# Dilated-attention softmax: the max subtraction and the exponential sum moved from the Vector engine to the Tensor engine, with a new order of work

A Trainium2 kernel in raw Bass, reviewed for correctness before it was run.

## The reference

~~~python
import numpy as np
import jax
import jax.numpy as jnp
def _softmax(x, axis=-1):
    return jax.nn.softmax(x, axis=axis)
def _gelu(x):
    return jax.nn.gelu(x, approximate=True)
def _silu(x):
    return jax.nn.silu(x)
def _sigmoid(x):
    return jax.nn.sigmoid(x)
def _layernorm(x, axis=-1, eps=1e-05):
    m = jnp.mean(x, axis=axis, keepdims=True)
    v = jnp.var(x, axis=axis, keepdims=True)
    return (x - m) / jnp.sqrt(v + eps)
def _scatter_add(tgt, idx, src, axis=0):
    return tgt.at[idx].add(src)
def _segment_sum(src, seg, n):
    return jax.ops.segment_sum(src, seg, n)
kernel_name = 'mk_conv_preact_d2_conv_nchw512_r4_0ec2b3'
def setup_inputs(seed: int=0):
    np.random.seed(seed)
    _w = jnp.asarray
    def _rec_inputs():
        import jax
        import jax.numpy as jnp
        _gk = jax.random.key(seed)
        x = -0.0003929 + 0.9999 * jax.random.normal(jax.random.fold_in(_gk, 1), (8, 128, 16, 16), jnp.float32)
        return x
    x = _rec_inputs()
    def _L0_conv_setup():
        import jax, jax.numpy as jnp
        import numpy as np
        KERNEL = 3
        DILATIONS = (1, 2, 4, 8)
        NUM_HEADS = 8
        def _unfold3x3(x, dil):
            B, d, H, W = x.shape
            p = dil * (KERNEL - 1) // 2
            xp = jnp.pad(x, ((0, 0), (0, 0), (p, p), (p, p)))
            patches = [xp[:, :, i * dil:i * dil + H, j * dil:j * dil + W] for i in range(KERNEL) for j in range(KERNEL)]
            return jnp.stack(patches, axis=2)
        def _dilate_attention(q, k, v, dil, heads):
            B, d, H, W = q.shape
            hd = d // heads
            scale = hd ** (-0.5)
            N = H * W
            kk = KERNEL * KERNEL
            qh = q.reshape(B, heads, hd, N)
            kp = _unfold3x3(k, dil).reshape(B, heads, hd, kk, N)
            vp = _unfold3x3(v, dil).reshape(B, heads, hd, kk, N)
            attn = jnp.einsum('bhdn,bhdkn->bhnk', qh, kp) * scale
            attn = jax.nn.softmax(attn, axis=-1)
            out = jnp.einsum('bhnk,bhdkn->bnhd', attn, vp)
            return out.reshape(B, H, W, d)
        key = jax.random.key(seed)
        k1, k2, k3 = jax.random.split(key, 3)
        dim = 128
        B, H, W = (8, 16, 16)
        x = jax.random.normal(k1, (B, dim, H, W), dtype=jnp.float32)
        w_qkv = jax.random.normal(k2, (3 * dim, dim), dtype=jnp.float32) * dim ** (-0.5)
        w_gate = jax.random.normal(k3, (len(DILATIONS), dim), dtype=jnp.float32) * dim ** (-0.5)
        b_gate = jnp.zeros((len(DILATIONS),), dtype=jnp.float32)
        return {'x': x, 'w_qkv': w_qkv, 'w_gate': w_gate, 'b_gate': b_gate}
    _L0_conv_all = _L0_conv_setup()
    _L0_conv_in = {k: v for k, v in _L0_conv_all.items() if k in ('w_qkv', 'w_gate', 'b_gate')}
    del _L0_conv_all
    def _L1_conv_setup():
        import jax, jax.numpy as jnp
        import numpy as np
        INC = 128
        OUC = 128
        DIM_1H = 32
        NUM_HS = INC // DIM_1H
        key = jax.random.key(seed)
        k1, k2, k3, k4, k5 = jax.random.split(key, 5)
        embedx = jax.random.normal(k1, (16, INC, 16, 16), dtype=jnp.float32)
        W_qkv = jax.random.normal(k2, (OUC, INC), dtype=jnp.float32) * INC ** (-0.5)
        b_qkv = jax.random.normal(k3, (OUC,), dtype=jnp.float32) * 0.02
        W_proj = jax.random.normal(k4, (OUC, INC), dtype=jnp.float32) * INC ** (-0.5)
        b_proj = jax.random.normal(k5, (OUC,), dtype=jnp.float32) * 0.02
        return {'embedx': embedx, 'W_qkv': W_qkv, 'b_qkv': b_qkv, 'W_proj': W_proj, 'b_proj': b_proj}
    _L1_conv_all = _L1_conv_setup()
    _L1_conv_in = {k: v for k, v in _L1_conv_all.items() if k in ('W_qkv', 'b_qkv', 'W_proj', 'b_proj')}
    del _L1_conv_all
    return {'x': x, 'L0_conv_w_qkv': _L0_conv_in['w_qkv'], 'L0_conv_w_gate': _L0_conv_in['w_gate'], 'L0_conv_b_gate': _L0_conv_in['b_gate'], 'L1_conv_W_qkv': _L1_conv_in['W_qkv'], 'L1_conv_b_qkv': _L1_conv_in['b_qkv'], 'L1_conv_W_proj': _L1_conv_in['W_proj'], 'L1_conv_b_proj': _L1_conv_in['b_proj']}
def reference(x, L0_conv_w_qkv, L0_conv_w_gate, L0_conv_b_gate, L1_conv_W_qkv, L1_conv_b_qkv, L1_conv_W_proj, L1_conv_b_proj):
    import jax
    import jax.numpy as jnp
    def _L0_conv_ref(x, w_qkv, w_gate, b_gate):
        import jax, jax.numpy as jnp
        import numpy as np
        KERNEL = 3
        DILATIONS = (1, 2, 4, 8)
        NUM_HEADS = 8
        def _unfold3x3(x, dil):
            B, d, H, W = x.shape
            p = dil * (KERNEL - 1) // 2
            xp = jnp.pad(x, ((0, 0), (0, 0), (p, p), (p, p)))
            patches = [xp[:, :, i * dil:i * dil + H, j * dil:j * dil + W] for i in range(KERNEL) for j in range(KERNEL)]
            return jnp.stack(patches, axis=2)
        def _dilate_attention(q, k, v, dil, heads):
            B, d, H, W = q.shape
            hd = d // heads
            scale = hd ** (-0.5)
            N = H * W
            kk = KERNEL * KERNEL
            qh = q.reshape(B, heads, hd, N)
            kp = _unfold3x3(k, dil).reshape(B, heads, hd, kk, N)
            vp = _unfold3x3(v, dil).reshape(B, heads, hd, kk, N)
            attn = jnp.einsum('bhdn,bhdkn->bhnk', qh, kp) * scale
            attn = jax.nn.softmax(attn, axis=-1)
            out = jnp.einsum('bhnk,bhdkn->bnhd', attn, vp)
            return out.reshape(B, H, W, d)
        B, C, H, W = x.shape
        nd = len(DILATIONS)
        bd = C // nd
        hpb = NUM_HEADS // nd
        qkv = jnp.einsum('bchw,oc->bohw', x, w_qkv)
        qkv = qkv.reshape(B, 3, nd, bd, H, W)
        outs = []
        for i, dil in enumerate(DILATIONS):
            q, k, v = (qkv[:, 0, i], qkv[:, 1, i], qkv[:, 2, i])
            o = _dilate_attention(q, k, v, dil, hpb)
            outs.append(jnp.transpose(o, (0, 3, 1, 2)))
        pooled = x.mean(axis=(2, 3))
        gate = jax.nn.softmax(pooled @ w_gate.T + b_gate, axis=-1)
        out = jnp.concatenate([outs[i] * gate[:, i][:, None, None, None] for i in range(nd)], axis=1)
        return out
    def _L1_conv_ref(embedx, W_qkv, b_qkv, W_proj, b_proj):
        import jax, jax.numpy as jnp
        import numpy as np
        INC = 128
        OUC = 128
        DIM_1H = 32
        NUM_HS = INC // DIM_1H
        b, c, h, w = embedx.shape
        hw = h * w
        p = jnp.einsum('oc,bchw->bohw', W_qkv, embedx) + b_qkv[None, :, None, None]
        ph = p.reshape(b, NUM_HS, DIM_1H, hw)
        q = ph
        k = ph
        v = ph
        scale = hw ** (-0.5)
        att = jnp.einsum('bhdn,bhen->bhde', q, k) * scale
        att = jax.nn.softmax(att, axis=-1)
        out = jnp.einsum('bhde,bhen->bhdn', att, v).reshape(b, c, h, w)
        out = jnp.einsum('oc,bchw->bohw', W_proj, out) + b_proj[None, :, None, None]
        return out
    def _gn(v, G=32, eps=1e-05):
        B_, C_, H_, W_ = v.shape
        g = v.reshape(B_, G, C_ // G, H_, W_)
        m = jnp.mean(g, axis=(2, 3, 4), keepdims=True)
        s = jnp.var(g, axis=(2, 3, 4), keepdims=True)
        return ((g - m) / jnp.sqrt(s + eps)).reshape(v.shape)
    def _ln_c(v, eps=1e-06):
        m = jnp.mean(v, axis=1, keepdims=True)
        s = jnp.var(v, axis=1, keepdims=True)
        return (v - m) / jnp.sqrt(s + eps)
    def _ln_t(v, eps=1e-05):
        m = jnp.mean(v, axis=-1, keepdims=True)
        s = jnp.var(v, axis=-1, keepdims=True)
        return (v - m) / jnp.sqrt(s + eps)
    def _to_tokens(v):
        B_, C_, H_, W_ = v.shape
        return v.reshape(B_, C_, H_ * W_).transpose(0, 2, 1)
    def _from_tokens(t, like):
        B_, C_, H_, W_ = like.shape
        return t.transpose(0, 2, 1).reshape(B_, C_, H_, W_)
    x = x + _L0_conv_ref(_gn(x), L0_conv_w_qkv, L0_conv_w_gate, L0_conv_b_gate)
    x = x + _L1_conv_ref(_gn(x), L1_conv_W_qkv, L1_conv_b_qkv, L1_conv_W_proj, L1_conv_b_proj)
    return x
_drawn_inputs = setup_inputs
def setup_inputs(seed=0):
    import zlib
    import numpy as np
    out = dict(_drawn_inputs(seed))
    spreads = {'L0_conv_b_gate': (0.0, 0.543)}
    factors = {'L0_conv_w_gate': 8.0, 'L1_conv_b_qkv': 4.119, 'L1_conv_b_proj': 3.984}
    for name, (base, spread) in spreads.items():
        noise = np.random.default_rng([zlib.crc32(name.encode()), seed]).standard_normal(out[name].shape)
        drawn = base * np.exp(spread * noise) if base else spread * noise
        out[name] = jnp.asarray(drawn.astype(out[name].dtype))
    for name, factor in factors.items():
        out[name] = (out[name] * factor).astype(out[name].dtype)
    return out
~~~

## The kernel before

This version passed the check below.

Parts that the change does not touch are left out, as marked.

~~~python
from contextlib import ExitStack
import concourse.bass as bass
from concourse import mybir
P = 128
B, H, W = 8, 16, 16
N = H * W
DIL = (1, 2, 4, 8)
ND = len(DIL)
CD = P // ND
HEADS = 2
HD = CD // HEADS
KK = 9
PHASES = 2
SLOTS = B // PHASES
QP = N // 4
QR = H // 4
GC = 4
H1 = 4
HD1 = P // H1
PAD = [d if d < 4 else 0 for d in DIL]
ROWS = [H + 2 * p for p in PAD]
EPS = 1e-5
SCALE0 = float(HD) ** -0.5
SCALE1 = float(N) ** -0.5
CENTRE_FIRST = (1, 0, 2)
GB = 2
GROUPS = B // GB
NORM_ON_ACT = (4, 6, 1, 3, 5, 7)
NORM_ON_DVE = (2, 3)
POOL_SUMS = (ND, 2)
RSQRT_AFTER = ((1, 0, 4), (1, 1, 0))
F32 = mybir.dt.float32
ALU = mybir.AluOpType
ACT = mybir.ActivationFunctionType
AX = mybir.AxisListType
W_QKV, W_GATE, W_1T, W_PT, W_B1, W_BP, W_BG, W_END = 0, 384, 388, 516, 644, 645, 646, 650
C_ID, C_GRP, C_RED, C_BLK, C_DIL, C_END = 0, 128, 256, 384, 512, 516
def columns(d, ci):
    co = (ci - 1) * d
    return max(0, -co), min(W, W - co), co
def pieces(s):
    d = DIL[s]
    if PAD[s]:
        return [(3, 0, 1, 0, 0, 0, d, H)]
    return [(1, 1, 0, 0, 0, 0, 0, H), (2, 0, 2, d, -d, 0, d, H - d)]
def row_offsets(s, j):
    if PAD[s]:
        return 0, 3
    return (0 if QR * j >= DIL[s] else 1), (3 if QR * j + DIL[s] < H else 2)
def additions(s):
    pairs = [(3 * ci + 1, 3 * ci + ri) for ci, ri in ((1, 0), (0, 0), (1, 2), (0, 2), (2, 0))]
    pairs += [(4, 1), (7, 8), (4, 7)]
    after = [None, None, 0, 1, None, 3, 4, 6]
    return [(t, a, f) for (t, a), f in zip(pairs, after)]
ADDS = len(additions(0))
ADD_NEEDS = (1, 2, 2, 2, 3, 3, 3, 3)
def valid_rows(s, ri):
# ... lines 58 to 60 left out
    return max(0, -ro), min(H, H - ro)
def view(t, offset, dims, p0=0, parts=P):
    step = t[:].ap[0][0]
    return bass.AP(t, p0 * step + offset, [[step, parts]] + [list(x) for x in dims if x[1] > 1])
def build(nc, x, wpack, consts, selc, out):
    with ExitStack() as ctx:
        def sb(name, shape, dtype=F32):
            return ctx.enter_context(nc.sbuf_tensor(name, shape, dtype))
        def sem(name):
            return ctx.enter_context(nc.semaphore(name))
        xt = sb("xt", [P, B, N])
        xn = sb("xn", [P, B, N])
        wp = sb("wp", [P, W_END])
        cs = sb("cs", [P, C_END])
        sel = sb("sel", [P, 2, ND, P])
        q = sb("q", [P, ND, PHASES, N])
        k = [sb(f"k{s}", [P, PHASES, ROWS[s], W]) for s in range(ND)]
        v = [sb(f"v{s}", [P, PHASES, ROWS[s], W]) for s in range(ND)]
        qk = [sb(f"qk{s}", [P, KK, N]) for s in range(ND)]
        pv = [sb(f"pv{s}", [P, KK, N]) for s in range(ND)]
        acc = sb("acc", [P, PHASES, ND, N])
        shifted = sb("shifted", [P, KK, QP])
        expd = sb("expd", [P, KK, QP])
        prob = sb("prob", [P, PHASES, KK, QP])
        smax = sb("smax", [P, QP])
        ssum = sb("ssum", [P, QP])
        srec = sb("srec", [P, QP])
        sums = sb("sums", [P, B, 2])
        sums1 = sb("sums1", [P, B, 2])
        gst = sb("gst", [P, B, 2])
        gsq = sb("gsq", [P, B])
        gvar = sb("gvar", [P, B])
        mhalf = sb("mhalf", [P, B])
        rstd = sb("rstd", [P, B])
        nbias = sb("nbias", [P, B])
        warm = sb("warm", [P, 1])
        pooled = sb("pooled", [P, B])
        pexp = sb("pexp", [P, PHASES, P])
# ... lines 99 to 122 left out
        ps = ctx.enter_context(nc.psum_tensor("ps", [P, 8, 512], F32))
        SC = (4, 6)
        ST = 7
        PROJ_BANKS = (0, 1, 2, 3, 6)
        IDLE_BANK = 5
        BANK = (4, 6, 0, 2)
        Q_IN_PSUM = [(0, s, PHASES - 1) for s in range(2, ND)]
# ... lines 130 to 147 left out
        xn_ready = sem("xn_ready")
        xn_act_ready = sem("xn_act_ready")
        pexp_ready = sem("pexp_ready")
        glog_ready = sem("glog_ready")
        gate_ready = sem("gate_ready")
        gshift_ready = sem("gshift_ready")
        gexp_ready = sem("gexp_ready")
        proj_ready = sem("proj_ready")
        proj_copied = sem("proj_copied")
        q_ready = sem("q_ready")
        qk_ready = sem("qk_ready")
        scores_ready = sem("scores_ready")
        shift_ready = sem("shift_ready")
        exp_ready = sem("exp_ready")
        prob_ready = sem("prob_ready")
        spread_ready = sem("spread_ready")
        pv_ready = sem("pv_ready")
        added = sem("added")
        dve_added = sem("dve_added")
        restored = sem("restored")
        xn1_act_ready = sem("xn1_act_ready")
        xn1_ready = sem("xn1_ready")
        pT_ready = sem("pT_ready")
        pT_copied = sem("pT_copied")
        att_ready = sem("att_ready")
        ashift_ready = sem("ashift_ready")
        aexp_ready = sem("aexp_ready")
# ... lines 175 to 192 left out
        def of_phase(ph):
            return slice(ph, B, PHASES)
        def operands(ph, s, n, target, slot):
            ci, ri = divmod(slot, 3)
            c0, c1, _ = columns(DIL[s], ci)
# ... lines 198 to 221 left out
        def _(pool):
# ... lines 223 to 225 left out
            for s in range(ND):
                if PAD[s]:
                    for t in (k[s], v[s]):
                        for r in (0, PAD[s] + H):
                            last = nc.gpsimd.memset(t[:, :, r:r + PAD[s], :], 0.0)
            last.then_inc(halo_zeroed, 1)
            pool_done = [0]
            def link(ins):
                pool_done[0] += 1
                ins.then_inc(pool_settled, 1)
# ... lines 236 to 260 left out
            for ph in range(PHASES):
                for s in range(POOL_SUMS[ph]):
                    for n, (target, slot, after) in enumerate(additions(s)):
# ... lines 264 to 268 left out
                        o, a, b = operands(ph, s, n, target, slot)
                        nc.gpsimd.tensor_tensor(o, a, b, ALU.add).then_inc(added, 1)
                        if (ph, s, n) in RSQRT_AFTER:
                            g = RSQRT_AFTER.index((ph, s, n))
# ... lines 273 to 277 left out
        def _(act):
            act.dma_start(cs[:, C_GRP:C_GRP + P], consts[:, C_GRP:C_GRP + P]).then_inc(grp_loaded, 16)
            act.wait_ge(cells_set, 1)
            nc.scalar.activation(warm[:], mhalf[:, 0:1], ACT.Exp)
# ... lines 282 to 287 left out
            def load_consts():
                act.dma_start(cs[:, C_ID:C_ID + P], consts[:, C_ID:C_ID + P]).then_inc(c_loaded, 16)
                act.dma_start(cs[:, C_RED:C_END], consts[:, C_RED:C_END]).then_inc(c_loaded, 16)
            def first_norm(b):
                act.wait_ge(nbias_ready, b % PHASES + 1)
                nc.scalar.activation(xn[:, b, :], xt[:, b, :], ACT.Identity, bias=nbias[:, b:b + 1],
                                     scale=rstd[:, b:b + 1]).then_inc(xn_act_ready, 1)
            def copy_tile(n):
                kind, s, ph = tiles[n]
                if n == 0:
                    act.wait_ge(halo_zeroed, 1)
                act.wait_ge(proj_ready, n + 1)
                src = ps[:, PROJ_BANKS[n % len(PROJ_BANKS)], 0:N]
                if kind == 0:
                    nc.scalar.copy(q[:, s, ph, :], src).then_inc(proj_copied, 1)
                else:
                    dst = (k, v)[kind - 1][s][:, ph, PAD[s]:PAD[s] + H, :]
                    nc.scalar.copy(dst, src.rearrange("p (r c) -> p r c", c=W)).then_inc(proj_copied, 1)
            def gate_exp():
                act.wait_ge(gshift_ready, 1)
                nc.scalar.activation(gex[:], gsh[:], ACT.Exp).then_inc(gexp_ready, 1)
            def softmax_exp(ph):
                act.wait_ge(shift_ready, ph + 1)
                if ph:
                    act.wait_ge(prob_ready, ph)
                nc.scalar.activation(expd[:], shifted[:], ACT.Exp, scale=SCALE0).then_inc(exp_ready, 1)
            def squares(g):
                for i in range(GB):
                    b = batch(g, i)
                    act.wait_ge(sum_ready, B + GB * g + i + 1)
                    nc.scalar.activation(pT[:, g, 2 * i:2 * i + 2, :].rearrange("p t n -> p (t n)"), x1[:, b, :],
                                         ACT.Square, accum_out=sums1[:, b, 1:2]).then_inc(square_ready, 1)
            def norm(g, i):
                act.wait_ge(nbias_ready, PHASES + g + 1)
                b = batch(g, i)
                nc.scalar.activation(xn1[:, g, i, :], x1[:, b, :], ACT.Identity, bias=nbias[:, b:b + 1],
                                     scale=rstd[:, b:b + 1]).then_inc(xn1_act_ready, 1)
            def copy_projection(g, i):
                act.wait_ge(p1_ready, GB * g + i + 1)
                nc.scalar.activation(p1[:, g, i, :], ps[:, BANK[g] + i, 0:N], ACT.Identity,
                                     bias=wp[:, W_B1:W_B1 + 1]).then_inc(p1_copied, 1)
            def copy_pT(g, i):
                act.wait_ge(pT_ready, GB * g + i + 1)
                nc.scalar.copy(pT[:, g, 2 * i:2 * i + 2, :].rearrange("p a n -> p (a n)"),
                               ps[:, BANK[g] + i, 0:N]).then_inc(pT_copied, 1)
            def attention_exp(g):
                act.wait_ge(ashift_ready, g + 1)
                nc.scalar.activation(aex[:, g], ash[:, g], ACT.Exp, scale=SCALE1).then_inc(aexp_ready, 1)
            def copy_fused(g, i):
                act.wait_ge(mT_ready, GB * g + i + 1)
                nc.scalar.copy(mT[:, g, i, :], ps[:, BANK[g] + i, 0:P]).then_inc(mT_copied, 1)
            for n in range(8):
                square_sum(n)
# ... lines 341 to 343 left out
                copy_tile(n)
            first_norm(1)
            first_norm(3)
            copy_tile(4)
            load_consts()
            copy_tile(5)
            copy_tile(6)
            first_norm(5)
            first_norm(7)
            for n in range(7, 11):
                copy_tile(n)
            gate_exp()
            for n in range(11, 18):
                copy_tile(n)
            softmax_exp(0)
            for n in range(18, len(tiles)):
                copy_tile(n)
            softmax_exp(1)
            squares(0)
            squares(1)
            for i in range(2):
                norm(0, i)
            for i in range(2):
                norm(1, i)
            for i in range(2):
                copy_projection(0, i)
            copy_projection(1, 0)
            for i in range(2):
# ... lines 372 to 398 left out
        def _(dve):
            settled = [0]
            def link(ins):
                settled[0] += 1
                ins.then_inc(dve_settled, 1)
                dve.wait_ge(dve_settled, settled[0])
            link(nc.vector.memset(signs[:, 0:1], -1.0))
            link(nc.vector.memset(signs[:, 1:2], 1.0))
# ... lines 407 to 409 left out
            def norm_variance(n, bs, bank):
                dve.wait_ge(gstats_ready, n + 1)
                count = len(range(B)[bs])
                link(nc.vector.tensor_tensor(gst[:, bs, :], ps[:, bank, 0:2 * count].rearrange("p (b t) -> p b t", t=2),
                                             view(signs, 0, [[0, count], [1, 2]]), ALU.mult))
                link(nc.vector.tensor_tensor(gsq[:, bs], gst[:, bs, 0], gst[:, bs, 0], ALU.mult))
                nc.vector.scalar_tensor_tensor(out=gvar[:, bs], in0=gst[:, bs, 1], scalar=EPS, in1=gsq[:, bs],
                                               op0=ALU.add, op1=ALU.subtract).then_inc(var_ready, 1)
            def norm_bias(n, bs):
                dve.wait_ge(rstd_ready, n + 1)
                nc.vector.tensor_tensor(nbias[:, bs], gst[:, bs, 0], rstd[:, bs], ALU.mult).then_inc(nbias_ready, 1)
            def first_variance(ph):
                norm_variance(ph, of_phase(ph), ST)
# ... lines 423 to 428 left out
            def channel_sum(n):
                ph, j = divmod(n, SLOTS)
                b = PHASES * j + ph
                dve.wait_ge(x_loaded[n // 2], 16)
                nc.vector.tensor_reduce(sums[:, b, 0:1], xt[:, b, :], AX.X, ALU.add).then_inc(sum_ready, 1)
            def first_norm(b):
                dve.wait_ge(nbias_ready, b % PHASES + 1)
                nc.vector.tensor_scalar(xn[:, b, :], xt[:, b, :], rstd[:, b:b + 1], nbias[:, b:b + 1],
                                        ALU.mult, ALU.add).then_inc(xn_ready, 1)
            def gate_shift():
                dve.wait_ge(glog_ready, 1)
                link(nc.vector.tensor_tensor(glog[:], ps[:, ST, 32:32 + PHASES * ND].rearrange("p (h s) -> p h s", s=ND),
                                             view(wp, W_BG, [[0, PHASES], [1, ND]]), ALU.add))
                link(nc.vector.tensor_reduce(gmax[:], glog[:], AX.X, ALU.max))
                nc.vector.tensor_tensor(gsh[:], glog[:], view(gmax, 0, [[1, PHASES], [0, ND]]),
                                        ALU.subtract).then_inc(gshift_ready, 1)
            def multiply_qk(ph, s, ci):
                if ci == 0:
                    dve.wait_ge(proj_copied, tiles.index((1, s, ph)) + 1)
                if ph and ci == 0:
                    dve.wait_ge(scores_ready, s + 1)
                in_psum = (0, s, ph) in Q_IN_PSUM
                if in_psum and ci == 0:
                    dve.wait_ge(q_ready, len(Q_IN_PSUM))
                c0, c1, co = columns(DIL[s], ci)
                for n, ri, dri, r0, dr, a0, da, rows in pieces(s):
                    o = view(qk[s], (3 * ci + ri) * N + r0 * W + c0, [[dri * N + dr * W, n], [W, rows], [1, c1 - c0]])
                    a = view(ps if in_psum else q, (q_columns(s) if in_psum else (s * PHASES + ph) * N) + r0 * W + c0,
                             [[dr * W, n], [W, rows], [1, c1 - c0]])
                    b = view(k[s], (ph * ROWS[s] + a0) * W + c0 + co, [[da * W, n], [W, rows], [1, c1 - c0]])
                    last = nc.vector.tensor_tensor(o, a, b, ALU.mult)
                if ci == 2:
                    last.then_inc(qk_ready, 1)
            def softmax_shift(ph):
                dve.wait_ge(scores_ready, ND * (ph + 1))
                link(nc.vector.tensor_reduce(smax[:], view(ps, 512 * SC[ph], [[1, QP], [256, 3], [QP, 3]]), AX.XY, ALU.max))
                if ph:
                    dve.wait_ge(exp_ready, ph)
                nc.vector.tensor_tensor(shifted[:].rearrange("p (c r) n -> p c r n", r=3),
                                        view(ps, 512 * SC[ph], [[256, 3], [QP, 3], [1, QP]]),
                                        view(smax, 0, [[0, 3], [0, 3], [1, QP]]), ALU.subtract).then_inc(shift_ready, 1)
            def softmax_divide(ph):
                dve.wait_ge(exp_ready, ph + 1)
                link(nc.vector.tensor_reduce(ssum[:], view(expd, 0, [[1, QP], [QP, KK]]), AX.X, ALU.add))
                link(nc.vector.reciprocal(srec[:], ssum[:]))
                dve.wait_ge(gate_ready, 1)
                nc.vector.scalar_tensor_tensor(out=prob[:, ph, :, :], in0=expd[:], scalar=gate[:, ph:ph + 1],
                                               in1=view(srec, 0, [[0, KK], [1, QP]]), op0=ALU.mult, op1=ALU.mult
                                               ).then_inc(prob_ready, 1)
            def multiply_pv(ph, s, chunk):
                ci = CENTRE_FIRST[chunk]
                c = 12 * ph + 3 * s + chunk
                if chunk == 0:
                    dve.wait_ge(proj_copied, tiles.index((2, s, ph)) + 1)
                dve.wait_ge(spread_ready, c + 1)
                if ph and chunk == 0:
                    dve.wait_ge(added, ADDS * (s + 1))
                c0, c1, co = columns(DIL[s], ci)
                nc_ = c1 - c0
                for n, ri, dri, r0, dr, a0, da, rows in pieces(s):
                    o = view(pv[s], (3 * ci + ri) * N + r0 * W + c0, [[dri * N + dr * W, n], [W, rows], [1, nc_]])
                    if ci == 1 and n == 1:
                        o = view(acc, (ph * ND + s) * N, [[W, rows], [1, nc_]])
                    a = view(ps, 1024 * (c % 2) + 64 * r0 + W * ri + c0, [[W * dri + 64 * dr, n], [64, rows], [1, nc_]])
                    b = view(v[s], (ph * ROWS[s] + a0) * W + c0 + co, [[da * W, n], [W, rows], [1, nc_]])
                    last = nc.vector.tensor_tensor(o, a, b, ALU.mult)
                last.then_inc(pv_ready, 1)
            def add_neighbours(ph, s):
                done = ADDS * (s - POOL_SUMS[ph])
                for n, (target, slot, after) in enumerate(additions(s)):
                    if n == 0 or ADD_NEEDS[n] > ADD_NEEDS[n - 1]:
                        dve.wait_ge(pv_ready, 12 * ph + 3 * s + ADD_NEEDS[n])
                    if after is not None:
                        dve.wait_ge(dve_added, done + after + 1)
                    o, a, b = operands(ph, s, n, target, slot)
                    nc.vector.tensor_tensor(o, a, b, ALU.add).then_inc(dve_added, 1)
            def first_residual(g):
                for i in range(GB):
                    dve.wait_ge(restored, GB * g + i + 1)
                    b = batch(g, i)
                    nc.vector.scalar_tensor_tensor(out=x1[:, b, :], in0=ps[:, BANK[g] + i, 0:N], scalar=1.0,
                                                   in1=xt[:, b, :], op0=ALU.mult, op1=ALU.add,
                                                   accum_out=sums1[:, b, 0:1]).then_inc(sum_ready, 1)
            def attention_shift(g):
                dve.wait_ge(att_ready, g + 1)
                att = ps[:, BANK[g]:BANK[g] + GB, 0:HD1]
                link(nc.vector.tensor_reduce(amax[:, g], att, AX.X, ALU.max))
                nc.vector.tensor_tensor(ash[:, g], att, view(amax, GB * g, [[1, GB], [0, HD1]]),
                                        ALU.subtract).then_inc(ashift_ready, 1)
            def attention_divide(g):
                dve.wait_ge(aexp_ready, g + 1)
                link(nc.vector.tensor_reduce(asum[:, g], aex[:, g], AX.X, ALU.add))
                link(nc.vector.reciprocal(arec[:, g], asum[:, g]))
# ... lines 522 to 526 left out
            def second_residual(g, i):
                dve.wait_ge(fin_ready, GB * g + i + 1)
                b = batch(g, i)
                nc.vector.scalar_tensor_tensor(out=x1[:, b, :], in0=ps[:, BANK[g] + i, 0:N],
                                               scalar=wp[:, W_BP:W_BP + 1], in1=x1[:, b, :], op0=ALU.add,
                                               op1=ALU.add).then_inc(out_ready, 1)
            def norm(g, i):
                b = batch(g, i)
                dve.wait_ge(nbias_ready, PHASES + g + 1)
                nc.vector.tensor_scalar(xn1[:, g, i, :], x1[:, b, :], rstd[:, b:b + 1], nbias[:, b:b + 1],
                                        ALU.mult, ALU.add).then_inc(xn1_ready, 1)
            for n in range(5):
                channel_sum(n)
# ... lines 540 to 547 left out
            for i in range(3):
                multiply_qk(0, 0, i)
            for i in range(3):
                multiply_qk(0, 1, i)
            for i in range(2):
                multiply_qk(0, 2, i)
            gate_shift()
            multiply_qk(0, 2, 2)
            for i in range(3):
                multiply_qk(0, 3, i)
            for i in range(2):
                multiply_qk(1, 0, i)
            softmax_shift(0)
            multiply_qk(1, 0, 2)
            multiply_qk(1, 1, 0)
            softmax_divide(0)
            for i in range(1, 3):
                multiply_qk(1, 1, i)
            multiply_qk(1, 2, 0)
            for i in range(3):
                multiply_pv(0, 0, i)
            for i in range(1, 3):
                multiply_qk(1, 2, i)
            for i in range(2):
                multiply_pv(0, 1, i)
            for i in range(3):
                multiply_qk(1, 3, i)
            multiply_pv(0, 1, 2)
            for i in range(3):
                multiply_pv(0, 2, i)
            softmax_shift(1)
            for i in range(2):
                multiply_pv(0, 3, i)
            softmax_divide(1)
            multiply_pv(0, 3, 2)
            for i in range(3):
                multiply_pv(1, 0, i)
            multiply_pv(1, 1, 0)
            first_residual(0)
            multiply_pv(1, 1, 1)
            second_variance(0)
            first_residual(1)
            multiply_pv(1, 1, 2)
            second_variance(1)
            for i in range(2):
                multiply_pv(1, 2, i)
            second_norm_bias(0)
            second_norm_bias(1)
            multiply_pv(1, 2, 2)
            multiply_pv(1, 3, 0)
            add_neighbours(1, 2)
# ... lines 599 to 628 left out
        def _(pe):
            def mm(o, w, m, start=True, stop=True):
                return nc.tensor.matmul(o, w, m, start=start, stop=stop)
            def keep_clock(n, bank=IDLE_BANK):
                for _ in range(n):
                    mm(ps[:, bank, 0:P], xt[:, 0, 0:P], xt[:, 0, 0:P])
            def first_stats(ph):
# ... lines 636 to 641 left out
                mm(ps[:, ST, 0:2 * SLOTS].rearrange("p (j t) -> p j t", t=2), cs[:, C_GRP:C_GRP + P],
                   sums[:, of_phase(ph), :]).then_inc(gstats_ready, 1)
            def project(n):
                kind, s, ph = tiles[n]
                if n == 0:
                    pe.wait_ge(w_loaded, 16)
                bank = PROJ_BANKS[n % len(PROJ_BANKS)]
                if n >= len(PROJ_BANKS):
                    pe.wait_ge(proj_copied, n - len(PROJ_BANKS) + 1)
                w0 = W_QKV + P * kind + CD * s
                for j in range(SLOTS):
                    b = PHASES * j + ph
                    if n % (3 * ND) == 0:
                        every = [PHASES * i + h for h in range(PHASES) for i in range(SLOTS)]
                        same = [x for x in every if (x in NORM_ON_ACT) == (b in NORM_ON_ACT)]
                        pe.wait_ge(xn_act_ready if b in NORM_ON_ACT else xn_ready, same.index(b) + 1)
                    last = mm(ps[32 * j:32 * j + 32, bank, 0:N], wp[:, w0:w0 + CD], xn[:, b, :])
                last.then_inc(proj_ready, 1)
            def project_query(s):
                pe.wait_ge(shift_ready, 1)
                for j in range(SLOTS):
                    last = mm(view(ps, q_columns(s), [[1, N]], 32 * j, 32), wp[:, W_QKV + CD * s:W_QKV + CD * s + CD],
                              xn[:, PHASES * j + PHASES - 1, :])
                last.then_inc(q_ready, 1)
            def gate_logits():
                pe.wait_ge(pexp_ready, PHASES)
                pe.wait_ge(var_ready, PHASES)
                for ph in range(PHASES):
                    last = mm(ps[:, ST, 32 + ND * ph:32 + ND * ph + ND], pexp[:, ph, :], wp[:, W_GATE:W_GATE + ND])
                last.then_inc(glog_ready, 1)
            def sum_scores(ph, s):
                if s == 0 and ph:
                    pe.wait_ge(proj_copied, len(tiles))
                    pe.wait_ge(gshift_ready, 1)
                if s == 0 and ph == 0:
                    pe.wait_ge(c_loaded, 32)
                pe.wait_ge(qk_ready, ND * ph + s + 1)
                w = cs[:, C_RED + 32 * s:C_RED + 32 * s + 32]
                for ci, n in ((0, 2), (2, 1)) if s == 0 else ((0, 1), (1, 1), (2, 1)):
                    c0, c1, _ = columns(DIL[s], ci) if s else (0, W, 0)
                    for j in range(4):
                        i0, i1 = row_offsets(s, j)
                        def dims(offset, slot):
                            if s == 0:
                                return [[offset, n], [slot, 3], [1, QP]]
                            return [[slot, i1 - i0], [W, QR], [1, c1 - c0]]
                        o = view(ps, 512 * SC[ph] + 256 * ci + QP * i0 + c0, dims(256, QP), 32 * j, 32)
                        m = view(qk[s], (3 * ci + i0) * N + QP * j + c0, dims(3 * N, N))
                        last = mm(o, w, m, start=(s == 0), stop=(s == ND - 1 and ci > 0))
                last.then_inc(scores_ready, 1)
            def spread(ph, s, chunk):
                ci = CENTRE_FIRST[chunk]
                c = 12 * ph + 3 * s + chunk
                if c % 12 == 0:
                    pe.wait_ge(prob_ready, ph + 1)
                if c == 0:
                    pe.wait_ge(sel_loaded, 64)
                    pe.wait_ge(proj_copied, len(tiles))
                if c >= 2:
                    pe.wait_ge(pv_ready, c - 1)
                c0, c1, _ = columns(DIL[s], ci)
                for j in (0, 2, 1, 3):
                    i0, i1 = row_offsets(s, j)
                    dims = lambda slot, row: [[slot, i1 - i0], [row, QR], [1, c1 - c0]]
                    o = view(ps, 1024 * (c % 2) + 64 * QR * j + W * i0 + c0, dims(W, 64))
                    half = 64 * (j // 2)
                    m = view(prob, (ph * KK + 3 * ci + i0) * QP + c0, dims(QP, W), half, 64)
                    last = mm(o, sel[half:half + 64, j % 2, s, :], m)
                last.then_inc(spread_ready, 1)
            def restore(g):
                ph, first = g // 2, GB * (g % 2)
                if g % 2 == 0:
                    pe.wait_ge(added, ADDS * sum(POOL_SUMS[:ph + 1]))
                    if POOL_SUMS[ph] < ND:
                        pe.wait_ge(dve_added, ADDS * (ND - POOL_SUMS[ph]))
                if ph == 0:
                    pe.wait_ge(shift_ready, g + 1)
                    pe.wait_ge(qk_ready, ND * PHASES)
                if g == 2:
                    pe.wait_ge(pv_ready, 12 * PHASES)
                for i in range(GB):
                    for s in range(ND):
                        last = mm(ps[32 * s:32 * s + 32, BANK[g] + i, 0:N],
                                  ident[:, 32 * (first + i):32 * (first + i) + 32], acc[:, ph, s, :])
                    last.then_inc(restored, 1)
            def group_stats(g):
                pe.wait_ge(sum_ready, B + GB * (g + 1))
                pe.wait_ge(square_ready, B + GB * (g + 1))
                mm(ps[:, BANK[g], 0:2 * GB].rearrange("p (i t) -> p i t", t=2), cs[:, C_GRP:C_GRP + P],
                   sums1[:, group(g), :]).then_inc(gstats_ready, 1)
            def project_second(g, i):
                if g in NORM_ON_DVE:
                    pe.wait_ge(xn1_ready, GB * (g - NORM_ON_DVE[0]) + i + 1)
                else:
                    pe.wait_ge(xn1_act_ready, GB * g + i + 1)
                mm(ps[:, BANK[g] + i, 0:N], wp[:, W_1T:W_1T + P], xn1[:, g, i, :]).then_inc(p1_ready, 1)
            def transpose(g, i):
                pe.wait_ge(p1_copied, GB * g + i + 1)
                for t in range(2):
                    last = nc.tensor.transpose(ps[:, BANK[g] + i, P * t:P * t + P],
                                               p1[:, g, i, P * t:P * t + P], ident)
                last.then_inc(pT_ready, 1)
            def attention(g):
                for i in range(GB):
                    pe.wait_ge(pT_copied, GB * g + i + 1)
                    for t in range(2):
                        for h in range(H1):
                            w = pT[:, g, 2 * i + t, HD1 * h:HD1 * h + HD1]
                            last = mm(ps[32 * h:32 * h + 32, BANK[g] + i, 0:HD1], w, w,
                                      start=(t == 0), stop=(t == 1))
                last.then_inc(att_ready, 1)
            def fuse(g, i):
                pe.wait_ge(ablk_ready, GB * g + i + 1)
                mm(ps[:, BANK[g] + i, 0:P], ablk[:, g, i, :], wp[:, W_PT:W_PT + P]).then_inc(mT_ready, 1)
            def finish(g, i):
                pe.wait_ge(mT_copied, GB * g + i + 1)
                mm(ps[:, BANK[g] + i, 0:N], mT[:, g, i, :], p1[:, g, i, :]).then_inc(fin_ready, 1)
            pe.wait_ge(x_loaded[0], 16)
            keep_clock(4)
            first_stats(0)
            keep_clock(5)
            first_stats(1)
            for n in range(11):
                project(n)
            gate_logits()
            sum_scores(0, 0)
            project(11)
            project(12)
            sum_scores(0, 1)
            project(13)
            project(14)
            for i in range(2, 4):
                sum_scores(0, i)
            for n in range(15, 18):
                project(n)
            for i in range(2, ND):
                project_query(i)
            for n in range(18, len(tiles)):
                project(n)
            sum_scores(1, 0)
            for i in range(2):
                spread(0, 0, i)
            keep_clock(3)
            spread(0, 0, 2)
            for i in range(2):
                spread(0, 1, i)
            sum_scores(1, 1)
            keep_clock(1)
            spread(0, 1, 2)
            spread(0, 2, 0)
            sum_scores(1, 2)
            keep_clock(1)
            for i in range(1, 3):
                spread(0, 2, i)
            sum_scores(1, 3)
            for i in range(2):
                spread(0, 3, i)
            keep_clock(2)
            spread(0, 3, 2)
            keep_clock(6)
            for i in range(3):
                spread(1, 0, i)
            spread(1, 1, 0)
            restore(0)
            spread(1, 1, 1)
            group_stats(0)
            restore(1)
            spread(1, 1, 2)
            group_stats(1)
            for i in range(2):
                spread(1, 2, i)
            keep_clock(2, BANK[1] + 1)
            spread(1, 2, 2)
            keep_clock(1, BANK[1] + 1)
            spread(1, 3, 0)
            for i in range(2):
                project_second(0, i)
# ... lines 819 to 860 left out
def kernel(**inputs):
    import numpy as np
    import concourse.bacc as bacc
    from concourse.bass_utils import run_bass_kernel_spmd
    def get(name):
        return np.asarray(inputs[name])
    wpack = np.concatenate([
        get("L0_conv_w_qkv").T, get("L0_conv_w_gate").T, get("L1_conv_W_qkv").T, get("L1_conv_W_proj").T,
        get("L1_conv_b_qkv")[:, None], get("L1_conv_b_proj")[:, None],
        np.broadcast_to(get("L0_conv_b_gate"), (P, ND))], axis=1)
    p = np.arange(P)
    score = np.arange(32)
    head_of = 2 * (p // CD) + p % CD // HD
    reduce_ = np.zeros((P, ND, 32), np.float32)
    for s in range(ND):
        reduce_[p, s, 8 * s + head_of] = 1
    consts = np.concatenate([
        np.eye(P, dtype=np.float32), (p[:, None] // GC == p // GC).astype(np.float32) / (GC * N), reduce_.reshape(P, -1),
        (p[:, None] // HD1 == p // HD1).astype(np.float32),
        (p[:, None] % 32 // 8 == np.arange(ND)).astype(np.float32)], axis=1)
    selc = np.zeros((32, ND, P), np.float32)
    for s in range(ND):
        selc[:, s, :] = score[:, None] == 8 * s + head_of
    arrays = {"x_dram": np.ascontiguousarray(get("x").reshape(B, P, N)),
              "wpack_dram": np.ascontiguousarray(wpack), "consts_dram": np.ascontiguousarray(consts),
              "selc_dram": selc}
    nc = bacc.Bacc("TRN2", target_bir_lowering=False, num_devices=1)
    args = [nc.dram_tensor(n, a.shape, mybir.dt.from_np(a.dtype), kind="ExternalInput").ap() for n, a in arrays.items()]
    out = nc.dram_tensor("out_dram", (B, P, N), F32, kind="ExternalOutput").ap()
    build(nc, *args, out)
    r = run_bass_kernel_spmd(nc, [arrays], core_ids=[0])
    return r.results[0]["out_dram"].reshape(B, P, H, W)
~~~

## The change

The change takes two passes of the local softmax off the busy Vector engine. The row maximum is subtracted by a matmul of a negated identity that accumulates onto the scores in PSUM, and the Scalar engine then takes the exponential straight from PSUM. The nine exponentials are summed by identity matmuls into the second score bank, where the Vector engine reads them for the reciprocal. The `shifted` and `ssum` buffers go away, and the streams of the three engines are reordered so that the new steps overlap with projections and spreads.

~~~diff
--- before.py
+++ after.py
@@ -33,9 +33,9 @@
 ALU = mybir.AluOpType
 ACT = mybir.ActivationFunctionType
 AX = mybir.AxisListType
 W_QKV, W_GATE, W_1T, W_PT, W_B1, W_BP, W_BG, W_END = 0, 384, 388, 516, 644, 645, 646, 650
-C_ID, C_GRP, C_RED, C_BLK, C_DIL, C_END = 0, 128, 256, 384, 512, 516
+C_ID, C_GRP, C_RED, C_BLK, C_DIL, C_NEG, C_END = 0, 128, 256, 384, 512, 516, 644
 def columns(d, ci):
     co = (ci - 1) * d
     return max(0, -co), min(W, W - co), co
 def pieces(s):
@@ -78,13 +78,11 @@
         v = [sb(f"v{s}", [P, PHASES, ROWS[s], W]) for s in range(ND)]
         qk = [sb(f"qk{s}", [P, KK, N]) for s in range(ND)]
         pv = [sb(f"pv{s}", [P, KK, N]) for s in range(ND)]
         acc = sb("acc", [P, PHASES, ND, N])
-        shifted = sb("shifted", [P, KK, QP])
         expd = sb("expd", [P, KK, QP])
         prob = sb("prob", [P, PHASES, KK, QP])
         smax = sb("smax", [P, QP])
-        ssum = sb("ssum", [P, QP])
         srec = sb("srec", [P, QP])
         sums = sb("sums", [P, B, 2])
         sums1 = sb("sums1", [P, B, 2])
         gst = sb("gst", [P, B, 2])
@@ -156,10 +154,12 @@
         proj_copied = sem("proj_copied")
         q_ready = sem("q_ready")
         qk_ready = sem("qk_ready")
         scores_ready = sem("scores_ready")
+        max_ready = sem("max_ready")
         shift_ready = sem("shift_ready")
         exp_ready = sem("exp_ready")
+        ssum_ready = sem("ssum_ready")
         prob_ready = sem("prob_ready")
         spread_ready = sem("spread_ready")
         pv_ready = sem("pv_ready")
         added = sem("added")
@@ -309,9 +309,10 @@
             def softmax_exp(ph):
                 act.wait_ge(shift_ready, ph + 1)
                 if ph:
                     act.wait_ge(prob_ready, ph)
-                nc.scalar.activation(expd[:], shifted[:], ACT.Exp, scale=SCALE0).then_inc(exp_ready, 1)
+                nc.scalar.activation(expd[:].rearrange("p (c r) n -> p c (r n)", r=3),
+                                     view(ps, 512 * SC[ph], [[256, 3], [1, 3 * QP]]), ACT.Exp, scale=SCALE0).then_inc(exp_ready, 1)
             def squares(g):
                 for i in range(GB):
                     b = batch(g, i)
                     act.wait_ge(sum_ready, B + GB * g + i + 1)
@@ -352,12 +353,12 @@
             first_norm(7)
             for n in range(7, 11):
                 copy_tile(n)
             gate_exp()
-            for n in range(11, 18):
+            for n in range(11, 17):
                 copy_tile(n)
             softmax_exp(0)
-            for n in range(18, len(tiles)):
+            for n in range(17, len(tiles)):
                 copy_tile(n)
             softmax_exp(1)
             squares(0)
             squares(1)
@@ -458,20 +459,17 @@
                     b = view(k[s], (ph * ROWS[s] + a0) * W + c0 + co, [[da * W, n], [W, rows], [1, c1 - c0]])
                     last = nc.vector.tensor_tensor(o, a, b, ALU.mult)
                 if ci == 2:
                     last.then_inc(qk_ready, 1)
-            def softmax_shift(ph):
+            def softmax_max(ph):
                 dve.wait_ge(scores_ready, ND * (ph + 1))
-                link(nc.vector.tensor_reduce(smax[:], view(ps, 512 * SC[ph], [[1, QP], [256, 3], [QP, 3]]), AX.XY, ALU.max))
                 if ph:
-                    dve.wait_ge(exp_ready, ph)
-                nc.vector.tensor_tensor(shifted[:].rearrange("p (c r) n -> p c r n", r=3),
-                                        view(ps, 512 * SC[ph], [[256, 3], [QP, 3], [1, QP]]),
-                                        view(smax, 0, [[0, 3], [0, 3], [1, QP]]), ALU.subtract).then_inc(shift_ready, 1)
+                    dve.wait_ge(shift_ready, ph)
+                nc.vector.tensor_reduce(smax[:], view(ps, 512 * SC[ph], [[1, QP], [256, 3], [QP, 3]]), AX.XY,
+                                        ALU.max).then_inc(max_ready, 1)
             def softmax_divide(ph):
-                dve.wait_ge(exp_ready, ph + 1)
-                link(nc.vector.tensor_reduce(ssum[:], view(expd, 0, [[1, QP], [QP, KK]]), AX.X, ALU.add))
-                link(nc.vector.reciprocal(srec[:], ssum[:]))
+                dve.wait_ge(ssum_ready, ph + 1)
+                link(nc.vector.reciprocal(srec[:], ps[:, SC[ph] + 1, 0:QP]))
                 dve.wait_ge(gate_ready, 1)
                 nc.vector.scalar_tensor_tensor(out=prob[:, ph, :, :], in0=expd[:], scalar=gate[:, ph:ph + 1],
                                                in1=view(srec, 0, [[0, KK], [1, QP]]), op0=ALU.mult, op1=ALU.mult
                                                ).then_inc(prob_ready, 1)
@@ -556,27 +554,26 @@
             for i in range(3):
                 multiply_qk(0, 3, i)
             for i in range(2):
                 multiply_qk(1, 0, i)
-            softmax_shift(0)
+            softmax_max(0)
             multiply_qk(1, 0, 2)
-            multiply_qk(1, 1, 0)
+            for i in range(3):
+                multiply_qk(1, 1, i)
             softmax_divide(0)
-            for i in range(1, 3):
-                multiply_qk(1, 1, i)
-            multiply_qk(1, 2, 0)
+            for i in range(3):
+                multiply_qk(1, 2, i)
             for i in range(3):
                 multiply_pv(0, 0, i)
-            for i in range(1, 3):
-                multiply_qk(1, 2, i)
             for i in range(2):
                 multiply_pv(0, 1, i)
             for i in range(3):
                 multiply_qk(1, 3, i)
             multiply_pv(0, 1, 2)
-            for i in range(3):
+            multiply_pv(0, 2, 0)
+            softmax_max(1)
+            for i in range(1, 3):
                 multiply_pv(0, 2, i)
-            softmax_shift(1)
             for i in range(2):
                 multiply_pv(0, 3, i)
             softmax_divide(1)
             multiply_pv(0, 3, 2)
@@ -657,9 +654,9 @@
                         pe.wait_ge(xn_act_ready if b in NORM_ON_ACT else xn_ready, same.index(b) + 1)
                     last = mm(ps[32 * j:32 * j + 32, bank, 0:N], wp[:, w0:w0 + CD], xn[:, b, :])
                 last.then_inc(proj_ready, 1)
             def project_query(s):
-                pe.wait_ge(shift_ready, 1)
+                pe.wait_ge(exp_ready, 1)
                 for j in range(SLOTS):
                     last = mm(view(ps, q_columns(s), [[1, N]], 32 * j, 32), wp[:, W_QKV + CD * s:W_QKV + CD * s + CD],
                               xn[:, PHASES * j + PHASES - 1, :])
                 last.then_inc(q_ready, 1)
@@ -688,8 +685,19 @@
                         o = view(ps, 512 * SC[ph] + 256 * ci + QP * i0 + c0, dims(256, QP), 32 * j, 32)
                         m = view(qk[s], (3 * ci + i0) * N + QP * j + c0, dims(3 * N, N))
                         last = mm(o, w, m, start=(s == 0), stop=(s == ND - 1 and ci > 0))
                 last.then_inc(scores_ready, 1)
+            def shift_scores(ph):
+                pe.wait_ge(max_ready, ph + 1)
+                for first, n in ((0, 2), (2, 1)):
+                    last = nc.tensor.matmul(view(ps, 512 * SC[ph] + 256 * first, [[256, n], [1, 3 * QP]]), cs[:, C_NEG:C_NEG + P],
+                              view(smax, 0, [[0, n], [0, 3], [1, QP]]), start=False, stop=True, skip_group_check=True)
+                last.then_inc(shift_ready, 1)
+            def sum_exponentials(ph):
+                pe.wait_ge(exp_ready, ph + 1)
+                for slot in range(KK):
+                    last = mm(ps[:, SC[ph] + 1, 0:QP], ident, expd[:, slot, :], start=(slot == 0), stop=(slot == KK - 1))
+                last.then_inc(ssum_ready, 1)
             def spread(ph, s, chunk):
                 ci = CENTRE_FIRST[chunk]
                 c = 12 * ph + 3 * s + chunk
                 if c % 12 == 0:
@@ -714,9 +722,9 @@
                     pe.wait_ge(added, ADDS * sum(POOL_SUMS[:ph + 1]))
                     if POOL_SUMS[ph] < ND:
                         pe.wait_ge(dve_added, ADDS * (ND - POOL_SUMS[ph]))
                 if ph == 0:
-                    pe.wait_ge(shift_ready, g + 1)
+                    pe.wait_ge(prob_ready, g + 1)
                     pe.wait_ge(qk_ready, ND * PHASES)
                 if g == 2:
                     pe.wait_ge(pv_ready, 12 * PHASES)
                 for i in range(GB):
@@ -771,13 +779,17 @@
             project(13)
             project(14)
             for i in range(2, 4):
                 sum_scores(0, i)
-            for n in range(15, 18):
+            for n in range(15, 17):
                 project(n)
+            shift_scores(0)
+            for n in range(17, 20):
+                project(n)
+            sum_exponentials(0)
             for i in range(2, ND):
                 project_query(i)
-            for n in range(18, len(tiles)):
+            for n in range(20, len(tiles)):
                 project(n)
             sum_scores(1, 0)
             for i in range(2):
                 spread(0, 0, i)
@@ -789,17 +801,17 @@
             keep_clock(1)
             spread(0, 1, 2)
             spread(0, 2, 0)
             sum_scores(1, 2)
-            keep_clock(1)
+            sum_scores(1, 3)
+            spread(0, 2, 1)
+            shift_scores(1)
+            spread(0, 2, 2)
+            spread(0, 3, 0)
+            sum_exponentials(1)
             for i in range(1, 3):
-                spread(0, 2, i)
-            sum_scores(1, 3)
-            for i in range(2):
                 spread(0, 3, i)
-            keep_clock(2)
-            spread(0, 3, 2)
-            keep_clock(6)
+            keep_clock(5)
             for i in range(3):
                 spread(1, 0, i)
             spread(1, 1, 0)
             restore(0)
@@ -876,9 +888,9 @@
         reduce_[p, s, 8 * s + head_of] = 1
     consts = np.concatenate([
         np.eye(P, dtype=np.float32), (p[:, None] // GC == p // GC).astype(np.float32) / (GC * N), reduce_.reshape(P, -1),
         (p[:, None] // HD1 == p // HD1).astype(np.float32),
-        (p[:, None] % 32 // 8 == np.arange(ND)).astype(np.float32)], axis=1)
+        (p[:, None] % 32 // 8 == np.arange(ND)).astype(np.float32), -np.eye(P, dtype=np.float32)], axis=1)
     selc = np.zeros((32, ND, P), np.float32)
     for s in range(ND):
         selc[:, s, :] = score[:, None] == 8 * s + head_of
     arrays = {"x_dram": np.ascontiguousarray(get("x").reshape(B, P, N)),
~~~

## The check

The check is the build for the chip, then a run in the instruction-level simulator with its race detector on. The run must end, and the outputs must be finite and agree with the reference within bounds. The ways it can end:

A. it passes
B. a data race: two accesses to the same memory (SBUF, PSUM or DRAM) that nothing orders, a PSUM bank conflict among them
C. a semaphore race: a wait that different increments can meet, or an increment or clear that is not ordered with a wait and can change what the wait sees
D. deadlock or hang: instructions wait on each other for ever, whether the build finds the cycle, the simulator stops, or the run times out
E. NaN or inf turns up in an output or on the way
F. wrong values: finite, but they differ from the reference by more than the check allows
G. a read of memory that was never written or still holds another tile's data, or an access out of bounds
H. the build refuses the kernel: no space, an operand or instruction that the hardware rules do not allow, or a check of the builder such as low-precision accumulation
I. the chip stops the program with an error

## The review, before the run

**Accumulating onto the scores.** `shift_scores` issues matmuls with `start=False` after the score groups have stopped. The Trainium skill's PSUM page says a matmul without the first flag adds where the written bit is set, and that the last flag changes nothing.
- For `s == 0`, `sum_scores` writes columns 0–191 and 256–447 of the first bank and 0–191 of the second, in all four quadrants, so every bit is set.
- Between `sum_scores(0, 3)` and `shift_scores(0)` the PE runs only `project(15)` and `project(16)`, in banks 0 and 1. In phase 1 it runs only `spread(0, 2, 1)`, in banks 2–3. No start touches the score banks.
- The output AP stays in one bank (256 + 192 = 448 ≤ 512). `skip_group_check=True` covers the reopened group.

**Order on the score banks.** The chain is `scores_ready`, DVE max, `max_ready`, PE shift, `shift_ready`, ACT exp, `exp_ready`, PE sum, `ssum_ready`, DVE reciprocal, `prob_ready`. Each link is a wait on the previous engine's completion. No two engines share banks 4–5 or 6–7 along it.

**Bank 5 is also `IDLE_BANK`.** The sums of phase 0 sit in its columns 0–63, and `keep_clock(3)` overwrites columns 0–127. That call follows `spread(0, 0, 0)`, which waits for `prob_ready` ≥ 1, so the reciprocal has finished. The later `keep_clock` calls on bank 5 find nothing live there.

**Queries in PSUM.** `q_columns` is not shown. The passing version ran `keep_clock` on bank 5 while these queries were live, so they belong in bank 4, where 2 × 256 columns fit exactly. `project_query` now waits on `exp_ready`, so the ACT read of bank 4 is over.

**Restores.** `restore(0)` and `restore(1)` wait for `prob_ready` 1 and 2. With the wait for `qk_ready` `ND * PHASES`, these cover the last readers of banks 4–5 and 6–7.

**SBUF reuse.**
- `smax`: the second max waits for `shift_ready` ≥ 1, so the PE has read the first one.
- `expd`: the second exp waits for `prob_ready` ≥ 1, which follows the PE sum and the DVE multiply.
- `srec`: written and read on DVE, with the `link` between the two kept.

**Deadlock, phase 0.** DVE needs the phase-1 key tile for `s=0` before `softmax_max(0)`. ACT copies through tile 16 before it blocks on `shift_ready`. Phase 1 starts at tile 12, so that key should lie well inside. `project(17..19)` need `proj_copied` 13–15, all available.

**Deadlock, phase 1.** `sum_scores(1, 3)` needs `qk_ready` 8, which DVE gives after `multiply_pv(0, 1, 1)` (spread 5, already issued). `softmax_max(1)` follows `multiply_pv(0, 2, 0)` (spread 7, issued before `sum_scores(1, 2)`). Spreads c=7 to c=11 need `pv_ready` 6 to 10. DVE reaches 8 without exp(1) and 10 once c=9 is out. `softmax_divide(1)` needs only `ssum_ready` 2 and spreads up to 11. No cycle appears.

**Counts.** `max_ready`, `shift_ready`, `exp_ready` and `ssum_ready` each rise once per phase from one engine. Spread order still runs c = 0 to 23.

**Constants.** The host array is 4·128 + 4 + 128 = 644 columns wide, equal to `C_END`. The DMA of `C_RED:C_END` brings the negated identity, and the PE waits for `c_loaded` 32 before using it. A hidden slice `C_DIL:C_END` would change width, but apart from that DMA the visible code slices by start plus size.

**Numerics.** The identity products add only exact zeros. exp(scale·(s − max)) is unchanged, and the exponential sum is fp32. Out-of-range neighbours still hold zero from the `s == 0` write.

**Least trusted place.** In `shift_scores` the output is `[P, 2, 192]` and the moving operand `[P, 2, 3, 64]`; the second pair is `[P, 192]` against `[P, 3, 64]`. The element counts agree (384 and 192) and the flattened order is the same. Every other visible matmul matches dimension by dimension, so a strict shape check in the builder would refuse this one. Nothing on the hardware side requires equal dimensions.

Chances: A 80%, B 4%, C 1%, D 3%, E 1%, F 3%, G 1%, H 6%, I 1%.

Forecast: A.

## The result

The version passed the check. It also gave the right result on a Trainium2 chip.

## An earlier try

An earlier version of this change deadlocked:

~~~text
DeadlockException: Deadlock detected!
simulate(): machine quiescent with 21 timeline(s) still parked — deadlock:
  core 0 I-122: parked on SemWait { wait: SyncWait { sync_type: semaphore, id: 137, ant_name: Some("pv_ready"), wait_mode: sem_ge_imm, wait_value: Some(1), wait_reg: None }, receive_overhead_ns: 35 }
  core 0 I-124: parked on DeviceAcquire { device: Engine { engine: Pool, component: WAIT_STAGE }, role: OTHER, parts: DeviceParts { mask: 65535, mode: 0 } }
  core 0 I-126: parked on DeviceAcquire { device: Engine { engine: Pool, component: WAIT_STAGE }, role: OTHER, parts: DeviceParts { mask: 65535, mode: 0 } }
  core 0 I-128: parked on DeviceAcquire { device: Engine { engine: Pool, component: WAIT_STAGE }, role: OTHER, parts: DeviceParts { mask: 65535, mode: 0 } }
  core 0 I-130: parked on DeviceAcquire { device: Engine { engine: Pool, component: WAIT_STAGE }, role: OTHER, parts: DeviceParts { mask: 65535, mode: 0 } }
  core 0 I-132: parked on DeviceAcquire { device: Engine { engine: Pool, component: WAIT_STAGE }, role: OTHER, parts: DeviceParts { mask: 65535, mode: 0 } }
[cut]
~~~

From that version to this one:

~~~diff
--- before.py
+++ after.py
@@ -782,19 +782,20 @@
                 sum_scores(0, i)
             for n in range(15, 17):
                 project(n)
             shift_scores(0)
             for n in range(17, 20):
                 project(n)
             sum_exponentials(0)
             for i in range(2, ND):
                 project_query(i)
-            project(20)
+            for n in range(20, len(tiles)):
+                project(n)
             sum_scores(1, 0)
             for i in range(2):
                 spread(0, 0, i)
             keep_clock(3)
             spread(0, 0, 2)
             for i in range(2):
                 spread(0, 1, i)
             sum_scores(1, 1)
             keep_clock(1)
~~~

## Why

**What decided between the tries.** The two versions differ in one place of the PE stream: `project(20)` alone against `for n in range(20, len(tiles)):`. The first deadlocked and the second passed. `len(tiles)` is not printed, but at 21 the two forms would be the same program, so it is at least 22.

In the earlier try the PE issues `project(20)` and then comes to `sum_scores(1, 0)`, which begins with `pe.wait_ge(proj_copied, len(tiles))`. ACT, in `for n in range(17, len(tiles)):`, reaches tile 21 and waits for `proj_ready` 22. In the printed stream no `project(21)` stands ahead of the PE's wait, and one behind it could not run. So that wait can never be met.

The rest follows. `spread(0, 0, 0)` lies behind it on the PE, DVE's `multiply_pv(0, 0, 0)` needs `spread_ready` 1, and Pool waits for the first `pv_ready`. The printed report shows that last link: `pv_ready` with `wait_value: Some(1)`. The PE and ACT lines are not among those printed, so their part is read from the code.

**Order in the score banks.** Scores, maximum, shift, exponential, sum and reciprocal form one chain. Each step waits for the one before: `pe.wait_ge(max_ready, ph + 1)`, `act.wait_ge(shift_ready, ph + 1)`, `pe.wait_ge(exp_ready, ph + 1)`, `dve.wait_ge(ssum_ready, ph + 1)`. The sum overwrites columns 0–63 of bank `SC[ph] + 1`, where the third group of scores stood, so its wait on `exp_ready` is essential. Waiting on `shift_ready` there would let the PE write a bank that ACT still reads (not run).

**Accumulation.** `shift_scores` uses `start=False`. The `s == 0` matmuls wrote every column of the scores in all four quadrants, and no start touches those banks in between, so the negated maximum is added. With `start=True` it would replace the scores, and all nine exponentials would be equal (not run). The run also settles that the builder accepts the differing shapes, `[P, 2, 192]` out and `[P, 2, 3, 64]` in.

**The idle bank.** The phase-0 sums lie in bank 5, which is `IDLE_BANK`. `keep_clock(3)` follows `spread(0, 0, 0)`, whose `prob_ready` wait puts the reciprocal before it. Placed ahead of that spread, the same call could overwrite the sums before DVE reads them (not run).

**Order of work.** ACT now blocks on `shift_ready` after tile 16, so the key that `multiply_qk(1, 0, 0)` needs must be at tile 16 or earlier, because `softmax_max(0)` stands behind it on DVE. The completed run shows that it is. In phase 1, `shift_scores(1)` needs `softmax_max(1)`, which stands behind `multiply_pv(0, 2, 0)` and so behind spread c=6. The PE issues that spread before `sum_scores(1, 2)`. Left behind `shift_scores(1)` together with `spread(0, 2, 1)`, it would close a cycle (not run); moved alone, it would let `spread(0, 2, 1)` meet DVE's wait for `spread_ready` 7 in its place.

**Buffers.** `smax` is rewritten only after `dve.wait_ge(shift_ready, ph)`, and `expd` only after `act.wait_ge(prob_ready, ph)`.

**Not settled.** `q_columns` and the tile list are left out. That the queries lie in bank 4 is an inference, though the clean race check agrees with it. No run left out a single wait, so none is shown to be needed.

## On a chip

This version also gave the right result on a Trainium2 chip, so the matmuls of `shift_scores` did not replace the scores there for these inputs. A softmax is unchanged by a common shift, so the right result alone does not show that the maximum was subtracted. By the Trainium skill's PSUM page, two engines overlapping in one bank and quadrant can return wrong data, near the edge of the overlap even without the error; one right run therefore says less about spacing than the chain of waits in the code does.

## The review in hindsight

The forecast was right. What decided it was following the score banks from `scores_ready` to `prob_ready`, together with the spread counts of phase 1 in real numbers, which left neither a race nor a cycle.

There is one real gap. On phase 0 the review says "`project(17..19)` need `proj_copied` 13–15, all available." and stops there. It did not go on to `for n in range(20, len(tiles)):` and match the total of projections with `pe.wait_ge(proj_copied, len(tiles))` in `sum_scores(1, 0)`. The earlier try failed exactly there, with `project(21)` missing. The same reading could have passed over that fault, although the `range(17, len(tiles))` loop on ACT and the single `project(20)` on the PE, taken with the length of the tile list, would have shown it before any run.

The place marked as least trusted, the differing shapes in `shift_scores`, turned out harmless.

## What to carry to other kernels

When a loop over tiles is split to slip new work in between, add up the pieces on every engine: the producer's trips, the consumer's trips and the final value waited for must agree. A missing producer trip can leave a wait that nothing can meet, and the report may first name a wait several links away, as its first line named `pv_ready` here.

When a matmul adds to a group that has already stopped, check that every column was written in every quadrant and that no start has touched the bank since. A bank used both for results and for idle matmuls needs the last reader ordered before the next idle call.
